# A change to a kernel

A Trainium2 kernel in raw Bass. Each change is traced through the code before it is run; then its result is given, and at the end why.

## The inputs

The reference program's inputs, by name, type and shape:

~~~text
x: float32 [3125, 64]
src: int32 [53125]
dst: int32 [53125]
edge_attr_16: float32 [53125, 16]
L0_gnn_W1: float32 [64, 64]
L0_gnn_b1: float32 [64]
L0_gnn_W2: float32 [64, 64]
L0_gnn_b2: float32 [64]
L0_gnn_gamma: float32 [64]
L0_gnn_beta: float32 [64]
L1_gnn_W1: float32 [64, 256]
L1_gnn_b1: float32 [256]
L1_gnn_W2: float32 [256, 256]
L1_gnn_b2: float32 [256]
L1_gnn_W3: float32 [256, 64]
L1_gnn_b3: float32 [64]
L2_gnn_enc_W: float32 [64, 64]
L2_gnn_enc_b: float32 [64]
L2_gnn_msg_W1: float32 [3, 144, 64]
L2_gnn_msg_b1: float32 [3, 64]
L2_gnn_msg_W2: float32 [3, 64, 64]
L2_gnn_msg_b2: float32 [3, 64]
L2_gnn_gru_Wih: float32 [3, 64, 192]
L2_gnn_gru_Whh: float32 [3, 64, 192]
L2_gnn_gru_bih: float32 [3, 192]
L2_gnn_gru_bhh: float32 [3, 192]
L2_gnn_ro_W1: float32 [64, 64]
L2_gnn_ro_b1: float32 [64]
L2_gnn_ro_W2: float32 [64, 64]
L2_gnn_ro_b2: float32 [64]
L3_gnn_W1: float32 [64, 64]
L3_gnn_a_src1: float32 [64]
L3_gnn_a_dst1: float32 [64]
L3_gnn_b1: float32 [64]
L3_gnn_W2: float32 [64, 64]
L3_gnn_a_src2: float32 [64]
L3_gnn_a_dst2: float32 [64]
L3_gnn_b2: float32 [64]
~~~

## The kernel

This version passes the check below. Parts that the changes do not touch are left out, as marked.

~~~python
from contextlib import ExitStack
import concourse.bass as bass
from concourse import mybir
F32 = mybir.dt.float32
I32 = mybir.dt.int32
ALU = mybir.AluOpType
ACT = mybir.ActivationFunctionType
AX = mybir.AxisListType
P = 128
N, E, D = 3125, 53125, 64
NT = -(-N // P)
NP = NT * P
L = -(-E // P)
COLS, SLOTS = 8, 2
L = -(-L // (COLS * SLOTS)) * COLS * SLOTS
EP = P * L
NG = L // COLS
TRIPS = NG // SLOTS
COUNT_FROM = 6
COUNT_TO = COUNT_FROM + -(-NT // 2)
NTP = -(-NT // 2) * 2
W = D + 1
WG = D + 2
HID = 256
EF = 16
CH = 512
NC = -(-NP // CH)
BN_EPS = LN_EPS = 1e-5
SLOPE = 0.2
BIG = 1e30
NLAYER = 3
ZERO_W = L * D // TRIPS
ZERO_STORES = TRIPS + 3
PARTS = 4
LP = L // PARTS
UNROLL = 5
SKIP = 1 << 20
NORM = [("std", "A"), ("norm", "V")]
PHASES = {
# ... lines 40 to 53 left out
UNFILLED = ("std", "norm", "tanh", "state", "gself", "gexp")
def is_filled(name):
    return not any(u in name for u in UNFILLED)
def wave(phase):
    names = [name for name, _ in PHASES[phase]]
    return [(names[k], step - k) for step in range(NC + len(names) - 1) for k in reversed(range(len(names)))
            if 0 <= step - k < NC]
ORDER = [item for phase in PHASES for item in wave(phase)]
WHO = {name: who for stages in PHASES.values() for name, who in stages}
# ... lines 63 to 66 left out
        FILLED_AT[_name, _c] = _count["P"]
    _count[WHO[_name]] += 1
    DONE_AT[_name, _c] = _count[WHO[_name]]
def tiles(c):
    return range(c * CH // P, min(NT, (c + 1) * CH // P))
def cols(c):
    return slice(c * CH, min(NP, (c + 1) * CH))
class Chain:
    def __init__(self, eng, sem):
        self.eng, self.sem, self.n, self.base = eng, sem, 0, None
    def value(self):
        return self.n if self.base is None else self.base + self.n
    def link(self, ins):
        ins.then_inc(self.sem, 1)
        self.n += 1
        self.eng.wait_ge(self.sem, self.value())
    def loop(self, i, per_trip):
        self.start, self.per_trip = self.n, per_trip
        self.base, self.n = i * per_trip, self.start
    def end(self, trips):
        assert self.n == self.start + self.per_trip, self.n - self.start
        self.base, self.n = None, self.start + trips * self.per_trip
def build(nc, a, out):
    with ExitStack() as ctx:
        ctx.enter_context(nc.allow_non_contiguous_dma(reason="a few columns of one value per partition"))
        def sb(name, shape, dt=F32):
            return ctx.enter_context(nc.sbuf_tensor(name, shape, dt))
        def sem(name):
            return ctx.enter_context(nc.semaphore(name))
        def dram(name, shape, dt=F32):
            return nc.dram_tensor(name, shape, dt, kind="Internal").ap()
# ... lines 98 to 100 left out
        q_at_start = dram("q_at_start", (EP, D))
# ... lines 102 to 105 left out
        big = sb("big", [P, L * WG])
        FM = [big[:, k * NP:(k + 1) * NP] for k in range(8)]
# ... lines 108 to 111 left out
        same = sb("same", [P, L])
# ... lines 113 to 119 left out
        xN = sb("xN", [P, NT, D])
        yN = sb("yN", [P, NT, W])
        gN = sb("gN", [P, NT, WG])
        ringG = sb("ringG", [P, SLOTS, COLS * WG])
        ringQ = sb("ringQ", [P, SLOTS, COLS * D])
        ringE = sb("ringE", [EF, SLOTS, COLS * P])
        idx_s = sb("idx_s", [P, SLOTS, COLS], I32)
# ... lines 127 to 133 left out
        node_f = sb("node_f", [P, NTP])
# ... lines 135 to 137 left out
        first = sb("first", [P, NT])
# ... lines 139 to 169 left out
        w_e = sb("w_e", [EF, NLAYER, D])
# ... lines 171 to 176 left out
        ro1, ro2, c_ro = sb("ro1", [P, D]), sb("ro2", [D, D]), sb("c_ro", [D, 2])
        gw = sb("gw", [D, 2, D])
        g_src, g_dst, g_b = sb("g_src", [P, 2, D]), sb("g_dst", [P, 2, D]), sb("g_b", [P, 2, D])
        ps = ctx.enter_context(nc.psum_tensor("ps", [P, 8, 512], F32))
        src_in, edges_in, x_in, weights_in = sem("src_in"), sem("edges_in"), sem("x_in"), sem("weights_in")
        consts_made = sem("consts_made")
        zero_made, zeros_out = sem("zero_made"), sem("zeros_out")
# ... lines 184 to 189 left out
        pens_ready, pens_turned = sem("pens_ready"), sem("pens_turned")
        filled, done_a, done_v = sem("filled"), sem("done_a"), sem("done_v")
        vchain = sem("vchain")
        staged = sem("staged")
        turn, turn_a = sem("turn"), sem("turn_a")
        gathered = [sem(f"gathered{s}") for s in range(SLOTS)]
        slot_open = [sem(f"slot_open{s}") for s in range(SLOTS)]
        q_in = [sem(f"q_in{s}") for s in range(SLOTS)]
        ef_in = [sem(f"ef_in{s}") for s in range(SLOTS)]
        edge_product = sem("edge_product")
        edge_summed = sem("edge_summed")
        summed = sem("summed")
# ... lines 202 to 205 left out
        q_scattered, q_row_in, q_row_out = sem("q_scattered"), sem("q_row_in"), sem("q_row_out")
# ... lines 207 to 213 left out
        def done(name, c):
            return (done_a if WHO[name] == "A" else done_v), DONE_AT[name, c]
        src_d, dst_d, x_d, ef_d = a["src"], a["dst"], a["x"], a["edge_attr_16"]
        FILL = lambda name, c: (filled, FILLED_AT[name, c])
        STATE = FM[1][D:P]
        pq = FM[6].rearrange("p (t d) -> p t d", t=NT)
        edge_rows = big[:, 3 * NP:3 * NP + NTP * L].bitcast(I32)
        def chunk_of(table, c):
            return table.rearrange("(t p) d -> p t d", p=P)[:, tiles(c).start:tiles(c).stop]
        def chunk(x, c, width=D):
            return x[:, tiles(c).start:tiles(c).stop, 0:width]
# ... lines 225 to 274 left out
            def store_sums(k, start, end):
                with sp.Fori(start, end) as i:
                    for s in range(SLOTS):
                        sp.wait_ge(summed, i * SLOTS + k * NG + s + 1)
                        sp.dma_start(sums_g[:, bass.ds((i * SLOTS + s) * COLS * D, COLS * D)],
                                     ringG[:, s, 0:COLS * D]).then_inc(slot_open[s], 16)
# ... lines 281 to 325 left out
        def _(pool):
            def made(ins, n):
                ins.then_inc(consts_made, 1)
                pool.wait_ge(consts_made, n)
# ... lines 330 to 336 left out
            def gather(out_ap, table, index):
                return pool.indirect_dma_start(out=out_ap, out_offset=None, in_=table,
                                               in_offset=bass.IndirectOffsetOnAxis(ap=index, axis=0))
            def scatter(table, index, in_ap):
                return pool.indirect_dma_start(out=table, out_offset=bass.IndirectOffsetOnAxis(ap=index, axis=0),
                                               in_=in_ap, in_offset=None, bounds_check=EP - 1, oob_is_err=False)
            def gather_pass(k, width, start=0, end=TRIPS):
                table = x_d if k == 0 else tab[k][:, :]
                if k:
                    pool.wait_ge(table_out, 16 * NC * k)
                with pool.Fori(start, end) as i:
                    for s in range(SLOTS):
                        pool.wait_ge(staged, i * SLOTS + k * NG + s + 1)
                        pool.sem_inc(turn, 1)
                        for u in range(COLS):
                            gather(ringG[:, s, u * width:(u + 1) * width], table,
                                   idx_s[:, s, u:u + 1]).then_inc(gathered[s], 16)
            def gather_sums(k):
                if k < 5:
                    for s in range(SLOTS):
                        pool.wait_ge(slot_open[s], 16 * ((k + 1) * TRIPS + 1))
                else:
                    pool.wait_ge(weighted_out, 16 * PARTS * (k - 4))
                source, width = (sums, D) if k < 5 else (sums_w, WG)
                for c in range(NC):
                    for t in tiles(c):
                        gather(gN[:, t, 0:width], source[:, :], end_i[:, t:t + 1]).then_inc(sums_in[c], 16)
# ... lines 364 to 399 left out
        def _(act):
            def stage_indices(k, i, s):
                act.wait_ge(slot_open[s], (i + (k * TRIPS + 1)) * 16)
                act.sem_inc(turn_a, 1)
                nc.scalar.copy(idx_s[:, s, :], src_i[:, bass.ds((i * SLOTS + s) * COLS, COLS)]).then_inc(staged, 1)
            def load_edges(l, i, s):
                act.wait_ge(edge_summed, i * SLOTS + l * NG + s + 1)
                act.dma_start(ringQ[:, s, :], q_g[:, bass.ds((i * SLOTS + s) * COLS * D, COLS * D)]
                              ).then_inc(q_in[s], 16)
                act.dma_start(ringE[:, s, :], ef_d[:, bass.ds((i * SLOTS + s) * COLS * P, COLS * P)]
                              ).then_inc(ef_in[s], 16)
            def drain(out_ap, in_ap, fn, bias=0.0):
                return nc.scalar.activation(out_ap, in_ap, fn, bias=bias)
            def run_wave(phase, work):
                for name, c in wave(phase):
                    if WHO[name] == "A":
                        if is_filled(name):
                            act.wait_ge(*FILL(name, c))
                        work[name](c, cols(c)).then_inc(done_a, 1)
            def bank(c, lo=0, hi=D):
                n = cols(c)
                return ps[lo:hi, c, 0:n.stop - n.start]
            def turn_to(array, rows=D):
                return lambda c, n: drain(array[0:rows, n], bank(c, 0, rows), ACT.Copy)
            def std(prev):
                def go(c, n):
                    act.wait_ge(*done(prev, c))
                    t = tiles(c)
                    return drain(rstd[:, t.start:t.stop], stat[:, t.start:t.stop], ACT.Sqrt)
                return go
            for s in range(SLOTS):
                act.sem_inc(slot_open[s], 16)
            act.sem_inc(edge_summed, SLOTS)
            act.wait_ge(src_in, 16)
            for s in range(SLOTS):
                stage_indices(0, 0, s)
            act.wait_ge(zero_made, 1)
            act.dma_start(ad_g, FM[0][:, 0:2 * L]).then_inc(zeros_out, 16)
            act.dma_start(sums[EP:EP + 1, :], FM[0][0:1, 0:D]).then_inc(zeros_out, 16)
            act.dma_start(sums_w[EP:EP + 1, :], FM[0][0:1, 0:WG]).then_inc(zeros_out, 16)
            act.dma_start(q_g[:, 0:ZERO_W], FM[0][:, 0:ZERO_W]).then_inc(zeros_out, 16)
            with act.Fori(1, TRIPS) as i:
# ... lines 442 to 446 left out
            run_wave("gin0", {
                "l0_T": turn_to(FM[0]),
                "l0_w1": lambda c, n: drain(FM[1][0:D, n], bank(c), ACT.Relu, c0[:, 0:1]),
                "l0_w2": lambda c, n: drain(FM[2][0:D, n], bank(c), ACT.Identity, c0[:, 1:2])})
            act.wait_ge(bn_scale_ready, 1)
            nc.scalar.activation(bn[:, 3:4], bn[:, 2:3], ACT.Sqrt).then_inc(bn_done, 1)
            act.wait_ge(bn_scale_ready, 2)
            nc.scalar.activation(FM[1][0:D, :], FM[2][0:D, :], ACT.Relu, bias=c0[:, 3:4],
                                 scale=bn[:, 5:6]).then_inc(bn_done, 1)
            run_wave("gin0_end", {"l0_std": std("l0_back")})
            with act.Fori(0, TRIPS) as i:
                for s in range(SLOTS):
                    stage_indices(1, i, s)
            run_wave("gin1", {
                "l1_T": turn_to(FM[0]),
                "l1_w1a": lambda c, n: drain(FM[1][:, n], bank(c, 0, P), ACT.Relu, c1[:, 0:1]),
# ... lines 463 to 467 left out
                "l2_T": turn_to(FM[0]),
                "enc": lambda c, n: drain(STATE[:, n], bank(c, D, P), ACT.Identity, enc_b[D:P])})
            for l in range(NLAYER):
                for s in range(SLOTS):
                    stage_indices(2 + l, 0, s)
                act.wait_ge(q_row_out, 16 * (l + 1))
                for s in range(SLOTS):
                    load_edges(l, 0, s)
                with act.Fori(1, TRIPS) as i:
                    for s in range(SLOTS):
                        stage_indices(2 + l, i, s)
                        load_edges(l, i, s)
                def gates(c, n, l=l):
                    drain(FM[4][D:P, n], bank(c), ACT.Sigmoid, b_z[0:D, l, 0:1])
                    return drain(FM[3][D:P, n], bank(c, D, P), ACT.Sigmoid, b_r[D:P, l, 0:1])
                def new_value(c, n, l=l):
                    act.wait_ge(*done(f"cell{l}", c))
                    return drain(FM[5][D:P, n], FM[5][D:P, n], ACT.Tanh, b_n[D:P, l, 0:1])
                run_wave(f"gru{l}", {
# ... lines 487 to 489 left out
                    "ro2": lambda c, n: drain(FM[3][0:D, n], bank(c), ACT.Identity, c_ro[:, 1:2]),
                    "l2_std": std("l2_back"), "gT0": turn_to(FM[0])})
            for l in range(2):
                with act.Fori(0, TRIPS) as i:
                    for s in range(SLOTS):
                        stage_indices(5 + l, i, s)
                act.wait_ge(gap_ready, l + 1)
                nc.scalar.activation(wgt[:], wgt[:], ACT.Exp).then_inc(weights_ready, 1)
                def self_weight(c, n, l=l):
                    act.wait_ge(*done(f"gself{l}", c))
                    t = tiles(c)
                    return drain(self_w[:, t.start:t.stop], self_w[:, t.start:t.stop], ACT.Exp)
                run_wave(f"gat{l}", {f"gexp{l}": self_weight, "gT1": turn_to(FM[0]), "l3_std": std("gcarry1")})
        @block.vector
        def _(v):
            chain = Chain(v, vchain)
            link = chain.link
            def wide(value, width=D):
                return value.unsqueeze(2).to_broadcast([P, value.shape[1], width])
            def leaky(out_ap, in_ap):
                return v.scalar_tensor_tensor(out_ap, in_ap, SLOPE, in_ap, ALU.mult, ALU.max)
            def banked(c, width=D):
                return ps[:, c, :].rearrange("p (t d) -> p t d", d=P)[:, 0:len(tiles(c)), 0:width]
            def run_wave(phase, work):
                for name, c in wave(phase):
                    if WHO[name] == "V":
                        work[name](c).then_inc(done_v, 1)
                        v.wait_ge(*done(name, c))
            v.memset(FM[0], 0.0).then_inc(zero_made, 1)
            link(v.memset(carry[:], 0.0))
            link(v.memset(carry_q[:], 0.0))
            v.wait_ge(edges_in, 5 * 16)
            link(v.tensor_copy(dst_f[:], dst_i[:]))
            link(v.memset(same[:, 0:1], 0.0))
            link(v.tensor_tensor(same[:, 1:L], dst_f[:, 1:L], dst_f[:, 0:L - 1], ALU.is_equal))
            v.wait_ge(consts_made, 6)
            link(v.tensor_copy(FM[2], FM[1].bitcast(I32)))
            v.tensor_scalar(spans[:], FM[2], dst_f[:, 0:1], None, ALU.is_gt).then_inc(rows_before, 1)
            link(v.tensor_copy(node_f[:], node_i[:]))
            link(v.tensor_copy(tail[:], tail_i[:]))
# ... lines 530 to 535 left out
            v.wait_ge(counts_ready, 1)
            link(v.tensor_scalar(edge_row[:, 0:NT], ps[:, 7, 0:NT], -1.0, 0.0, ALU.add, ALU.max))
            v.tensor_copy(edge_row_i[:], edge_row[:]).then_inc(edge_rows_ready, 1)
            def sum_columns(s, i, rows):
                for u in range(COLS):
                    now = rows[:, u * D:(u + 1) * D]
                    prev = carry[:] if u == 0 else rows[:, (u - 1) * D:u * D]
                    link(v.scalar_tensor_tensor(now, prev, same[:, bass.ds((i * SLOTS + s) * COLS + u, 1)], now,
                                                ALU.mult, ALU.add))
            def sum_group(k, s, i):
                rows = ringG[:, s, 0:COLS * D]
                sum_columns(s, i, rows)
                v.tensor_copy(carry[:], rows[:, (COLS - 1) * D:]).then_inc(summed, 1)
                v.wait_ge(summed, i * SLOTS + k * NG + s + 1)
            def sum_pass(k, start=0, end=TRIPS, counting=False):
                with v.Fori(start, end) as i:
                    chain.loop(i - start, SLOTS * (COLS + 2 * counting))
                    for s in range(SLOTS):
                        v.wait_ge(gathered[s], (i + (k * TRIPS + 1)) * 16 * COLS)
                        sum_group(k, s, i)
                        if counting:
                            t = (i - start) * SLOTS + s
                            link(v.tensor_scalar(logit[:], edge_rows[:, bass.ds(t * L, L)], 1.0, None, ALU.mult))
                            link(v.tensor_scalar(wgt[:], logit[:], node_f[:, bass.ds(t, 1)], 0.0, ALU.is_lt, ALU.add,
                                                 accum_out=count[:, bass.ds(t, 1)]))
                    chain.end(end - start)
            def message_pass(k, l):
                with v.Fori(0, TRIPS) as i:
                    chain.loop(i, SLOTS * (2 * COLS + 3))
                    for s in range(SLOTS):
                        v.wait_ge(q_in[s], (i + (l * TRIPS + 1)) * 16)
                        q, rows = ringQ[:, s, :], ringG[:, s, 0:COLS * D]
                        for u in range(COLS):
                            now = q[:, u * D:(u + 1) * D]
                            prev = carry_q[:] if u == 0 else q[:, (u - 1) * D:u * D]
                            link(v.scalar_tensor_tensor(now, prev, same[:, bass.ds((i * SLOTS + s) * COLS + u, 1)],
                                                        now, ALU.mult, ALU.add))
                        link(v.tensor_copy(carry_q[:], q[:, (COLS - 1) * D:]))
                        v.wait_ge(edge_product, i * SLOTS + l * NG + s + 1)
                        link(v.tensor_tensor(q, ps[:, 6 + s, :], q, ALU.add))
                        v.wait_ge(gathered[s], (i + (k * TRIPS + 1)) * 16 * COLS)
                        v.tensor_tensor(rows, rows, q, ALU.add).then_inc(edge_summed, 1)
                        v.wait_ge(edge_summed, i * SLOTS + l * NG + SLOTS + s + 1)
                        link(v.tensor_scalar(rows, rows, 0.0, None, ALU.max))
                        sum_group(k, s, i)
                    chain.end(TRIPS)
            def variance(c):
                y, t = chunk(yN, c), tiles(c)
                sq = chunk(FM[7][:, 0:NT * D].rearrange("p (t d) -> p t d", d=D), c)
                st = stat[:, t.start:t.stop]
                link(v.tensor_reduce(st, y, AX.X, ALU.add))
                link(v.tensor_scalar(st, st, 1.0 / D, None, ALU.mult))
                link(v.tensor_tensor(y, y, wide(st), ALU.subtract))
                link(v.tensor_tensor(sq, y, y, ALU.mult))
                link(v.tensor_reduce(st, sq, AX.X, ALU.add))
                return v.tensor_scalar(st, st, 1.0 / D, LN_EPS, ALU.mult, ALU.add)
            def norm(prefix, dst):
                def go(c):
                    t = tiles(c)
                    v.wait_ge(*done(prefix + "_std", c))
                    r = rstd[:, t.start:t.stop]
                    link(v.reciprocal(r, r))
                    return v.tensor_tensor(chunk(dst, c), chunk(yN, c), wide(r), ALU.mult)
                return go
            def back(name):
                def go(c):
                    v.wait_ge(*FILL(name, c))
                    link(v.tensor_tensor(chunk(yN, c), chunk(xN, c), banked(c), ALU.add))
                    return variance(c)
                return go
            def node_sums(name, k, extra):
                def go(c):
                    v.wait_ge(sums_in[c], 16 * len(tiles(c)) * (k + 1))
                    v.wait_ge(*FILL(name, c))
                    link(v.tensor_tensor(chunk(yN, c), chunk(gN, c), banked(c), ALU.add))
                    return extra(c)
                return go
            def add_x(c):
                return v.tensor_tensor(chunk(yN, c), chunk(yN, c), chunk(xN, c), ALU.add)
            def message_table(l):
                def go(c):
                    v.wait_ge(*FILL(f"pq{l}", c))
                    return v.tensor_tensor(chunk(pq, c, P), banked(c, P), b_pq[:, l, :].unsqueeze(1).to_broadcast(
                        [P, len(tiles(c)), P]), ALU.add)
                return go
# ... lines 621 to 665 left out
            link(v.reciprocal(bn[:, 4:5], bn[:, 3:4]))
            v.tensor_tensor(bn[:, 5:6], bn[:, 4:5], c0[:, 2:3], ALU.mult).then_inc(bn_scale_ready, 1)
            run_wave("gin0_end", {"l0_back": back("l0_back"), "l0_norm": norm("l0", xN)})
            sum_pass(1)
            v.wait_ge(table_out, 16 * NC)
            run_wave("gin1", {"l1_carry": node_sums("l1_carry", 1, add_x), "l1_back": back("l1_back"),
                              "l1_norm": norm("l1", xN), "pq0": message_table(0)})
# ... lines 673 to 685 left out
                    return v.tensor_copy(g[:, :, 0], logits[:, :, 1])
                return go
            for l in range(NLAYER):
                message_pass(2 + l, l)
                def count_edges(c):
                    t = tiles(c)
                    return v.tensor_copy(yN[:, t.start:t.stop, D], deg[:, t.start:t.stop])
                def cell(c, l=l):
                    v.wait_ge(*FILL(f"cell{l}", c))
                    v.wait_ge(*done(f"rz{l}", c))
                    n = cols(c)
                    w, x = n.stop - n.start, FM[5][D:P, n]
                    link(v.scalar_tensor_tensor(x, ps[D:P, c, 0:w], b_n[D:P, l, 1:2], FM[3][D:P, n], ALU.add,
                                                ALU.mult))
                    return v.tensor_tensor(x, x, ps[0:D, c, 0:w], ALU.add)
                def state(c, l=l):
                    v.wait_ge(*done(f"tanh{l}", c))
                    n = cols(c)
                    h, x = STATE[:, n], FM[5][D:P, n]
                    link(v.tensor_tensor(h, h, x, ALU.subtract))
                    link(v.tensor_tensor(h, h, FM[4][D:P, n], ALU.mult))
                    return v.tensor_tensor(h, h, x, ALU.add)
# ... lines 708 to 711 left out
            for l in range(2):
                k = 5 + l
                with v.Fori(0, TRIPS) as i:
                    for s in range(SLOTS):
                        v.wait_ge(gathered[s], (i + (k * TRIPS + 1)) * 16 * COLS)
                        v.tensor_scalar(big[:, bass.ds((i * SLOTS + s) * COLS * WG, COLS * WG)], ringG[:, s, :], 1.0,
                                        None, ALU.mult).then_inc(slot_open[s], 16)
                for s in range(SLOTS):
                    v.wait_ge(slot_open[s], 16 * ((k + 1) * TRIPS + 1))
                link(v.tensor_copy(logit[:], every[:, :, 0]))
                v.wait_ge(ad_in, 16 * (l + 1))
# ... lines 723 to 764 left out
                def self_gap(c, k=k):
                    v.wait_ge(sums_in[c], 16 * len(tiles(c)) * (k + 1))
                    t = slice(tiles(c).start, tiles(c).stop)
                    link(v.tensor_scalar(tmp[:, t], has[:, t], BIG, -BIG, ALU.mult, ALU.add))
                    link(v.tensor_tensor(tmp[:, t], tmp[:, t], gN[:, t, 0], ALU.add))
                    link(v.tensor_tensor(tmp[:, t], tmp[:, t], self_s[:, t], ALU.max))
                    return v.tensor_tensor(self_w[:, t], self_s[:, t], tmp[:, t], ALU.subtract)
# ... lines 772 to 792 left out
        def _(pe):
# ... lines 794 to 802 left out
            def run_wave(phase, work):
                names = [name for name, _ in PHASES[phase]]
                for name, c in wave(phase):
                    if is_filled(name):
                        k = names.index(name)
                        if k:
                            pe.wait_ge(*done(names[k - 1], c))
                        work[name](c).then_inc(filled, 1)
            def carries(tails, width=D):
                def go(c):
                    for j, t in enumerate(tiles(c)):
                        mm = pe.matmul(ps[:, c, j * P:j * P + width], spans[:, t * P:(t + 1) * P], tails,
                                       start=True, stop=True)
                    return mm
                return go
            def turn(source, width=D):
                def go(c):
                    for j, t in enumerate(tiles(c)):
                        mm = pe.transpose(ps[0:width, c, j * P:(j + 1) * P], source[:, t, 0:width], ident[:])
                    return mm
                return go
            def turn_back(source):
                def go(c):
                    for j, t in enumerate(tiles(c)):
                        mm = pe.transpose(ps[:, c, j * P:j * P + D], source[0:D, t * P:(t + 1) * P], ident[0:D, 0:D])
                    return mm
                return go
            def product(pairs, rows=D):
                def go(c):
                    n = cols(c)
                    for q, (wt, x) in enumerate(pairs):
                        mm = pe.matmul(ps[0:rows, c, 0:n.stop - n.start], wt, x[:, n], start=(q == 0),
                                       stop=(q == len(pairs) - 1))
                    return mm
                return go
            def node_product(x, wt, width):
                def go(c):
                    for j, t in enumerate(tiles(c)):
                        mm = pe.matmul(ps[:, c, j * P:j * P + width], x[:, t * P:(t + 1) * P], wt, start=True,
                                       stop=True)
                    return mm
                return go
            pe.wait_ge(summed, NG)
            run_wave("gin0", {"l0_carry": carries(carry[:]), "l0_T": turn(yN),
                              "l0_w1": product([(w01[:], FM[0][0:D])]), "l0_w2": product([(w02[:], FM[1][0:D])])})
            pe.wait_ge(bn_done, 2)
            run_wave("gin0_end", {"l0_back": turn_back(FM[1])})
            pe.wait_ge(summed, 2 * NG)
            run_wave("gin1", {
                "l1_carry": carries(carry[:]), "l1_T": turn(yN),
                "l1_w1a": product([(w11[:, 0:P], FM[0][0:D])], P), "l1_w1b": product([(w11[:, P:HID], FM[0][0:D])], P),
# ... lines 854 to 857 left out
                "pq0": node_product(STATE, w_pq[D:P, 0, :], 2 * D)})
            for l in range(NLAYER):
                pe.wait_ge(*done(f"pq{l}", NC - 1))
                with pe.Fori(0, TRIPS) as i:
                    for s in range(SLOTS):
                        pe.wait_ge(ef_in[s], (i + (l * TRIPS + 1)) * 16)
                        for u in range(COLS):
                            mm = pe.matmul(ps[:, 6 + s, u * D:(u + 1) * D], ringE[:, s, u * P:(u + 1) * P],
                                           w_e[:, l, :], start=True, stop=True)
                        mm.then_inc(edge_product, 1)
                pe.wait_ge(summed, (3 + l) * NG)
                work = {f"carry{l}": carries(carry[:]), f"T{l}": turn(yN, W),
                        f"agg{l}": product([(w_m2[:, l, :], FM[0][0:W])]),
# ... lines 871 to 887 left out
_LAID_OUT = ("x", "src", "dst", "edge_attr_16")
def kernel(**inputs):
# ... lines 890 to 893 left out
    arrays = {k: np.ascontiguousarray(v) for k, v in inputs.items() if k not in _LAID_OUT}
    x, src, dst, ef = (np.asarray(inputs[k]) for k in _LAID_OUT)
    arrays["x"] = np.concatenate([x, np.zeros((NP - N, D), x.dtype)])
    arrays["src"] = np.concatenate([src, np.zeros(EP - E, src.dtype)]).reshape(P, L)
    arrays["dst"] = np.concatenate([dst, np.full(EP - E, N, dst.dtype)]).reshape(P, L)
    arrays["none"] = np.full((1, 1), -1, dst.dtype)
    padded = np.concatenate([ef, np.zeros((EP - E, EF), ef.dtype)]).reshape(P, L, EF)
    arrays["edge_attr_16"] = np.ascontiguousarray(padded.transpose(2, 1, 0)).reshape(EF, L * P)
    aps = {k: nc.dram_tensor(f"in_{k}", v.shape, mybir.dt.from_np(v.dtype), kind="ExternalInput").ap()
           for k, v in arrays.items()}
    out = nc.dram_tensor("out_nodes", (N, D), F32, kind="ExternalOutput").ap()
# ... lines 905 to 908 left out
~~~

## The check

Each version is built for the chip and then run in the instruction-level simulator with its race detector on. The run must end, and the outputs must be finite and agree with the reference within bounds. A version can fail by a data race, a semaphore race, a deadlock, NaN or inf, wrong values, a read of memory that it has not written, or a refusal by the build. The simulator fills memory that was never written with NaN and refuses most reads of bytes that still belong to an earlier tile. The race detector takes semaphore waits and drains, with what follows from them, as order. Queue order serves between TensorE's matmuls and transposes, except in the row-tile case below; on another engine it does not order a compute instruction's write after an earlier compute instruction's read, whatever the distance. It also counts as data races, when nothing orders them, two engines on one PSUM bank and 32-partition quadrant, reads included; two matmuls from different row tiles of one tiling mode into one bank and quadrant; and two Pool instructions in which different Q7 cores both read or both write the same 16 partitions, the cores being counted from each operand's start partition. A wait on an engine's compute instruction covers its earlier compute instructions. Most reads of SBUF or PSUM bytes last written under another tensor's name are refused, padding included.

## Change 1, to the kernel above

~~~diff
--- before.py
+++ after.py
@@ -3,6 +3,8 @@
 from concourse import mybir
 F32 = mybir.dt.float32
 I32 = mybir.dt.int32
+I16 = mybir.dt.int16
+BF16 = mybir.dt.bfloat16
 ALU = mybir.AluOpType
 ACT = mybir.ActivationFunctionType
 AX = mybir.AxisListType
@@ -29,6 +31,8 @@
 SLOPE = 0.2
 BIG = 1e30
 NLAYER = 3
+PIECES = 4
+HOT = 4
 ZERO_W = L * D // TRIPS
 ZERO_STORES = TRIPS + 3
 PARTS = 4
@@ -67,6 +71,48 @@
         FILLED_AT[_name, _c] = _count["P"]
     _count[WHO[_name]] += 1
     DONE_AT[_name, _c] = _count[WHO[_name]]
+class Pass:
+    def __init__(self, k, span, step=0):
+        self.k, self.span = k, span
+        self.groups = span // COLS
+        self.bodies = L // span
+        self.hot = list(range(step - 1, span, step)) if step else []
+        self.step, self.u = step, len(self.hot)
+    def hot_in(self, j):
+        return [(b - j * COLS, n) for n, b in enumerate(self.hot) if b // COLS == j]
+    def gathers(self, j, use):
+        return COLS - (len(self.hot_in(j)) if use else 0)
+    def turn(self, i, j):
+        return i * (self.groups // SLOTS) + j // SLOTS
+    def pieces(self, j):
+        per = PIECES // self.groups
+        return range(j * per, (j + 1) * per)
+    def gathered(self, i, j, use):
+        s = j % SLOTS
+        mine = [g for g in range(self.groups) if g % SLOTS == s]
+        first = sum(self.gathers(g, False) for g in mine)
+        each = sum(self.gathers(g, bool(self.hot)) for g in mine)
+        here = sum(self.gathers(g, use) for g in mine if g <= j)
+        before = sum(p.total(s) for p in PASSES[:self.k])
+        return before + here + ((i - 1) * each + first if use else i * first)
+    def total(self, s):
+        mine = [g for g in range(self.groups) if g % SLOTS == s]
+        return sum(self.gathers(g, False) + (self.bodies - 1) * self.gathers(g, bool(self.hot)) for g in mine)
+    def unit(self, i):
+        return i - 1 + sum(p.bodies - 1 for p in PASSES[:self.k] if p.hot)
+    def run(self, eng, body):
+        if not self.hot:
+            with eng.Fori(0, self.bodies) as i:
+                body(i, False, False)
+            return
+        body(0, False, True)
+        with eng.Fori(1, self.bodies - 1) as i:
+            body(i, True, True)
+        body(self.bodies - 1, True, False)
+PASSES = [Pass(0, SLOTS * COLS), Pass(1, SLOTS * COLS, 5), Pass(2, 2 * SLOTS * COLS, COLS),
+          Pass(3, 2 * SLOTS * COLS, COLS), Pass(4, 2 * SLOTS * COLS, COLS), Pass(5, SLOTS * COLS),
+          Pass(6, SLOTS * COLS)]
+PIECE_TILES = [range(NT * j // PIECES, NT * (j + 1) // PIECES) for j in range(PIECES)]
 def tiles(c):
     return range(c * CH // P, min(NT, (c + 1) * CH // P))
 def cols(c):
@@ -177,6 +223,13 @@
         ro1, ro2, c_ro = sb("ro1", [P, D]), sb("ro2", [D, D]), sb("c_ro", [D, 2])
         gw = sb("gw", [D, 2, D])
         g_src, g_dst, g_b = sb("g_src", [P, 2, D]), sb("g_dst", [P, 2, D]), sb("g_b", [P, 2, D])
+        split = FM[0].bitcast(BF16).rearrange("p (t j) -> p t j", t=NT)[:, :, 0:3 * D]
+        hot = big[:, 2 * NP:4 * NP].bitcast(BF16).rearrange("p (t e) -> p t e", t=NT)
+        parts = FM[4][:, 0:HOT * 3 * D]
+        part_sum = FM[4][:, HOT * 3 * D:HOT * 4 * D]
+        rest = FM[5][:, 0:NT * D].rearrange("p (t d) -> p t d", d=D)
+        src_all = FM[7][:, 0:HOT * P].bitcast(I32)
+        src_hot = FM[7][:, HOT * P:HOT * P * 3 // 2].bitcast(I16)
         ps = ctx.enter_context(nc.psum_tensor("ps", [P, 8, 512], F32))
         src_in, edges_in, x_in, weights_in = sem("src_in"), sem("edges_in"), sem("x_in"), sem("weights_in")
         consts_made = sem("consts_made")
@@ -190,8 +243,12 @@
         pens_ready, pens_turned = sem("pens_ready"), sem("pens_turned")
         filled, done_a, done_v = sem("filled"), sem("done_a"), sem("done_v")
         vchain = sem("vchain")
+        split_ready = sem("split_ready")
+        src_all_in, src_hot_ready = sem("src_all_in"), sem("src_hot_ready")
+        hot_ready, hot_used = sem("hot_ready"), sem("hot_used")
+        parts_ready, parts_used = sem("parts_ready"), sem("parts_used")
         staged = sem("staged")
-        turn, turn_a = sem("turn"), sem("turn_a")
+        turn, turn_a, turn_v = sem("turn"), sem("turn_a"), sem("turn_v")
         gathered = [sem(f"gathered{s}") for s in range(SLOTS)]
         slot_open = [sem(f"slot_open{s}") for s in range(SLOTS)]
         q_in = [sem(f"q_in{s}") for s in range(SLOTS)]
@@ -344,13 +401,21 @@
                 table = x_d if k == 0 else tab[k][:, :]
                 if k:
                     pool.wait_ge(table_out, 16 * NC * k)
-                with pool.Fori(start, end) as i:
-                    for s in range(SLOTS):
-                        pool.wait_ge(staged, i * SLOTS + k * NG + s + 1)
+                way = PASSES[k]
+                def body(i, use, make):
+                    for j in range(way.groups):
+                        s = j % SLOTS
+                        pool.wait_ge(staged, i * way.groups + k * NG + j + 1)
                         pool.sem_inc(turn, 1)
                         for u in range(COLS):
-                            gather(ringG[:, s, u * width:(u + 1) * width], table,
-                                   idx_s[:, s, u:u + 1]).then_inc(gathered[s], 16)
+                            if not (use and j * COLS + u in way.hot):
+                                gather(ringG[:, s, u * width:(u + 1) * width], table,
+                                       idx_s[:, s, u:u + 1]).then_inc(gathered[s], 16)
+                if k:
+                    way.run(pool, body)
+                else:
+                    with pool.Fori(start, end) as i:
+                        body(i, False, False)
             def gather_sums(k):
                 if k < 5:
                     for s in range(SLOTS):
@@ -408,6 +473,40 @@
                               ).then_inc(q_in[s], 16)
                 act.dma_start(ringE[:, s, :], ef_d[:, bass.ds((i * SLOTS + s) * COLS * P, COLS * P)]
                               ).then_inc(ef_in[s], 16)
+            def load_sources(way, i):
+                act.wait_ge(src_hot_ready, way.unit(i) + 1)
+                act.dma_start(src_all[:, 0:way.u * P].rearrange("p (b e) -> p b e", e=P),
+                              a["src_columns"][bass.ds(i * way.span + way.step - 1, way.u, way.step), :]
+                              .partition_broadcast(P)).then_inc(src_all_in, 16)
+            def unit_work(way, i, use, make):
+                if make:
+                    n = way.unit(i + 1)
+                    act.wait_ge(src_all_in, (n + 1) * 16)
+                    act.wait_ge(hot_ready, (n + 1) * PIECES)
+                    act.sem_inc(turn_a, 1)
+                    nc.scalar.copy(src_hot[:, 0:way.u * P], src_all[:, 0:way.u * P]).then_inc(src_hot_ready, 1)
+                if use:
+                    n = way.unit(i)
+                    act.wait_ge(hot_used, (n + 2) * PIECES)
+                    act.wait_ge(parts_used, n + 1)
+                    nc.scalar.copy(parts[:, 0:way.u * 3 * D].rearrange("p (u j) -> p u j", j=3 * D),
+                                   ps[:, 0:way.u, 0:3 * D]).then_inc(parts_ready, 1)
+            def act_pass(k, edges=None):
+                way = PASSES[k]
+                def body(i, use, make):
+                    if make:
+                        load_sources(way, i + 1)
+                    for j in range(way.groups):
+                        s = j % SLOTS
+                        group = i * way.groups + j
+                        stage_indices(k, i * (way.groups // SLOTS) + j // SLOTS, s)
+                        if edges is not None:
+                            if isinstance(i, int) and i + j == 0:
+                                act.wait_ge(q_row_out, 16 * (edges + 1))
+                            load_edges(edges, i * (way.groups // SLOTS) + j // SLOTS, s)
+                        if j == 0:
+                            unit_work(way, i, use, make)
+                way.run(act, body)
             def drain(out_ap, in_ap, fn, bias=0.0):
                 return nc.scalar.activation(out_ap, in_ap, fn, bias=bias)
             def run_wave(phase, work):
@@ -430,6 +529,8 @@
             for s in range(SLOTS):
                 act.sem_inc(slot_open[s], 16)
             act.sem_inc(edge_summed, SLOTS)
+            act.sem_inc(src_hot_ready, 1)
+            act.sem_inc(parts_ready, 1)
             act.wait_ge(src_in, 16)
             for s in range(SLOTS):
                 stage_indices(0, 0, s)
@@ -454,9 +555,7 @@
             nc.scalar.activation(FM[1][0:D, :], FM[2][0:D, :], ACT.Relu, bias=c0[:, 3:4],
                                  scale=bn[:, 5:6]).then_inc(bn_done, 1)
             run_wave("gin0_end", {"l0_std": std("l0_back")})
-            with act.Fori(0, TRIPS) as i:
-                for s in range(SLOTS):
-                    stage_indices(1, i, s)
+            act_pass(1)
             run_wave("gin1", {
                 "l1_T": turn_to(FM[0]),
                 "l1_w1a": lambda c, n: drain(FM[1][:, n], bank(c, 0, P), ACT.Relu, c1[:, 0:1]),
@@ -468,15 +567,7 @@
                 "l2_T": turn_to(FM[0]),
                 "enc": lambda c, n: drain(STATE[:, n], bank(c, D, P), ACT.Identity, enc_b[D:P])})
             for l in range(NLAYER):
-                for s in range(SLOTS):
-                    stage_indices(2 + l, 0, s)
-                act.wait_ge(q_row_out, 16 * (l + 1))
-                for s in range(SLOTS):
-                    load_edges(l, 0, s)
-                with act.Fori(1, TRIPS) as i:
-                    for s in range(SLOTS):
-                        stage_indices(2 + l, i, s)
-                        load_edges(l, i, s)
+                act_pass(2 + l, l)
                 def gates(c, n, l=l):
                     drain(FM[4][D:P, n], bank(c), ACT.Sigmoid, b_z[0:D, l, 0:1])
                     return drain(FM[3][D:P, n], bank(c, D, P), ACT.Sigmoid, b_r[D:P, l, 0:1])
@@ -490,9 +581,7 @@
                     "ro2": lambda c, n: drain(FM[3][0:D, n], bank(c), ACT.Identity, c_ro[:, 1:2]),
                     "l2_std": std("l2_back"), "gT0": turn_to(FM[0])})
             for l in range(2):
-                with act.Fori(0, TRIPS) as i:
-                    for s in range(SLOTS):
-                        stage_indices(5 + l, i, s)
+                act_pass(5 + l)
                 act.wait_ge(gap_ready, l + 1)
                 nc.scalar.activation(wgt[:], wgt[:], ACT.Exp).then_inc(weights_ready, 1)
                 def self_weight(c, n, l=l):
@@ -518,6 +607,8 @@
             v.memset(FM[0], 0.0).then_inc(zero_made, 1)
             link(v.memset(carry[:], 0.0))
             link(v.memset(carry_q[:], 0.0))
+            v.sem_inc(hot_ready, PIECES)
+            v.sem_inc(parts_used, 1)
             v.wait_ge(edges_in, 5 * 16)
             link(v.tensor_copy(dst_f[:], dst_i[:]))
             link(v.memset(same[:, 0:1], 0.0))
@@ -536,49 +627,103 @@
             v.wait_ge(counts_ready, 1)
             link(v.tensor_scalar(edge_row[:, 0:NT], ps[:, 7, 0:NT], -1.0, 0.0, ALU.add, ALU.max))
             v.tensor_copy(edge_row_i[:], edge_row[:]).then_inc(edge_rows_ready, 1)
-            def sum_columns(s, i, rows):
+            def sum_columns(group, rows):
                 for u in range(COLS):
                     now = rows[:, u * D:(u + 1) * D]
                     prev = carry[:] if u == 0 else rows[:, (u - 1) * D:u * D]
-                    link(v.scalar_tensor_tensor(now, prev, same[:, bass.ds((i * SLOTS + s) * COLS + u, 1)], now,
+                    link(v.scalar_tensor_tensor(now, prev, same[:, bass.ds(group * COLS + u, 1)], now,
                                                 ALU.mult, ALU.add))
-            def sum_group(k, s, i):
+            def split_table(k, table):
+                link(v.tensor_copy(split[:, :, 0:D], table))
+                link(v.tensor_tensor(rest, table, split[:, :, 0:D], ALU.subtract))
+                link(v.tensor_copy(split[:, :, D:2 * D], rest))
+                v.tensor_tensor(split[:, :, 2 * D:], rest, split[:, :, D:2 * D], ALU.subtract).then_inc(split_ready, 1)
+            def make_pieces(way, i, j):
+                n = way.unit(i)
+                for q in way.pieces(j):
+                    v.wait_ge(src_hot_ready, n + 2)
+                    v.wait_ge(hot_used, n * PIECES + q + 1)
+                    v.sem_inc(turn_v, 1)
+                    for t in PIECE_TILES[q]:
+                        ins = v.tensor_scalar(hot[:, t, 0:way.u * P], src_hot[:, 0:way.u * P], node_f[:, t:t + 1],
+                                              None, ALU.is_equal)
+                    ins.then_inc(hot_ready, 1)
+            def take_products(way, i, j, s):
+                part = parts[:, 0:way.u * 3 * D].rearrange("p (u k d) -> p u k d", k=3, d=D)
+                both = part_sum[:, 0:way.u * D].rearrange("p (u d) -> p u d", d=D)
+                if way.hot_in(j) and way.hot_in(j)[0][1] == 0:
+                    v.wait_ge(parts_ready, way.unit(i) + 2)
+                    v.sem_inc(turn_v, 1)
+                    link(v.tensor_tensor(both, part[:, :, 2], part[:, :, 1], ALU.add))
+                for u, n in way.hot_in(j):
+                    link(v.tensor_tensor(ringG[:, s, u * D:(u + 1) * D], both[:, n], part[:, n, 0], ALU.add))
+                if way.hot_in(j) and way.hot_in(j)[-1][1] == way.u - 1:
+                    v.sem_inc(parts_used, 1)
+            def sum_group(k, s, group):
                 rows = ringG[:, s, 0:COLS * D]
-                sum_columns(s, i, rows)
+                sum_columns(group, rows)
                 v.tensor_copy(carry[:], rows[:, (COLS - 1) * D:]).then_inc(summed, 1)
-                v.wait_ge(summed, i * SLOTS + k * NG + s + 1)
+                v.wait_ge(summed, group + (k * NG + 1))
             def sum_pass(k, start=0, end=TRIPS, counting=False):
                 with v.Fori(start, end) as i:
                     chain.loop(i - start, SLOTS * (COLS + 2 * counting))
                     for s in range(SLOTS):
                         v.wait_ge(gathered[s], (i + (k * TRIPS + 1)) * 16 * COLS)
-                        sum_group(k, s, i)
+                        sum_group(k, s, i * SLOTS + s)
                         if counting:
                             t = (i - start) * SLOTS + s
                             link(v.tensor_scalar(logit[:], edge_rows[:, bass.ds(t * L, L)], 1.0, None, ALU.mult))
                             link(v.tensor_scalar(wgt[:], logit[:], node_f[:, bass.ds(t, 1)], 0.0, ALU.is_lt, ALU.add,
                                                  accum_out=count[:, bass.ds(t, 1)]))
                     chain.end(end - start)
+            def pooled_pass(k):
+                way = PASSES[k]
+                def body(i, use, make):
+                    links = way.groups * COLS + (1 + way.u if use else 0)
+                    if not isinstance(i, int):
+                        chain.loop(i - 1, links)
+                    for j in range(way.groups):
+                        s = j % SLOTS
+                        v.wait_ge(gathered[s], way.gathered(i, j, use) * 16)
+                        if use:
+                            take_products(way, i, j, s)
+                        sum_group(k, s, i * way.groups + j)
+                        if make:
+                            make_pieces(way, i + 1, j)
+                    if not isinstance(i, int):
+                        chain.end(way.bodies - 2)
+                way.run(v, body)
             def message_pass(k, l):
-                with v.Fori(0, TRIPS) as i:
-                    chain.loop(i, SLOTS * (2 * COLS + 3))
-                    for s in range(SLOTS):
-                        v.wait_ge(q_in[s], (i + (l * TRIPS + 1)) * 16)
+                way = PASSES[k]
+                def body(i, use, make):
+                    links = way.groups * (2 * COLS + 3) + (1 + way.u if use else 0)
+                    if not isinstance(i, int):
+                        chain.loop(i - 1, links)
+                    for j in range(way.groups):
+                        s, turn = j % SLOTS, way.turn(i, j)
+                        group = i * way.groups + j
+                        v.wait_ge(q_in[s], (turn + (l * TRIPS + 1)) * 16)
                         q, rows = ringQ[:, s, :], ringG[:, s, 0:COLS * D]
                         for u in range(COLS):
                             now = q[:, u * D:(u + 1) * D]
                             prev = carry_q[:] if u == 0 else q[:, (u - 1) * D:u * D]
-                            link(v.scalar_tensor_tensor(now, prev, same[:, bass.ds((i * SLOTS + s) * COLS + u, 1)],
-                                                        now, ALU.mult, ALU.add))
+                            link(v.scalar_tensor_tensor(now, prev, same[:, bass.ds(group * COLS + u, 1)], now,
+                                                        ALU.mult, ALU.add))
                         link(v.tensor_copy(carry_q[:], q[:, (COLS - 1) * D:]))
-                        v.wait_ge(edge_product, i * SLOTS + l * NG + s + 1)
+                        v.wait_ge(edge_product, group + (l * NG + 1))
                         link(v.tensor_tensor(q, ps[:, 6 + s, :], q, ALU.add))
-                        v.wait_ge(gathered[s], (i + (k * TRIPS + 1)) * 16 * COLS)
+                        v.wait_ge(gathered[s], way.gathered(i, j, use) * 16)
+                        if use:
+                            take_products(way, i, j, s)
                         v.tensor_tensor(rows, rows, q, ALU.add).then_inc(edge_summed, 1)
-                        v.wait_ge(edge_summed, i * SLOTS + l * NG + SLOTS + s + 1)
+                        v.wait_ge(edge_summed, group + (l * NG + SLOTS + 1))
                         link(v.tensor_scalar(rows, rows, 0.0, None, ALU.max))
-                        sum_group(k, s, i)
-                    chain.end(TRIPS)
+                        sum_group(k, s, group)
+                        if make:
+                            make_pieces(way, i + 1, j)
+                    if not isinstance(i, int):
+                        chain.end(way.bodies - 2)
+                way.run(v, body)
             def variance(c):
                 y, t = chunk(yN, c), tiles(c)
                 sq = chunk(FM[7][:, 0:NT * D].rearrange("p (t d) -> p t d", d=D), c)
@@ -666,7 +811,8 @@
             link(v.reciprocal(bn[:, 4:5], bn[:, 3:4]))
             v.tensor_tensor(bn[:, 5:6], bn[:, 4:5], c0[:, 2:3], ALU.mult).then_inc(bn_scale_ready, 1)
             run_wave("gin0_end", {"l0_back": back("l0_back"), "l0_norm": norm("l0", xN)})
-            sum_pass(1)
+            split_table(1, xN[:])
+            pooled_pass(1)
             v.wait_ge(table_out, 16 * NC)
             run_wave("gin1", {"l1_carry": node_sums("l1_carry", 1, add_x), "l1_back": back("l1_back"),
                               "l1_norm": norm("l1", xN), "pq0": message_table(0)})
@@ -686,6 +832,7 @@
                     return v.tensor_copy(g[:, :, 0], logits[:, :, 1])
                 return go
             for l in range(NLAYER):
+                split_table(2 + l, pq[:, :, 0:D])
                 message_pass(2 + l, l)
                 def count_edges(c):
                     t = tiles(c)
@@ -713,7 +860,7 @@
                 k = 5 + l
                 with v.Fori(0, TRIPS) as i:
                     for s in range(SLOTS):
-                        v.wait_ge(gathered[s], (i + (k * TRIPS + 1)) * 16 * COLS)
+                        v.wait_ge(gathered[s], PASSES[k].gathered(i, s, False) * 16)
                         v.tensor_scalar(big[:, bass.ds((i * SLOTS + s) * COLS * WG, COLS * WG)], ringG[:, s, :], 1.0,
                                         None, ALU.mult).then_inc(slot_open[s], 16)
                 for s in range(SLOTS):
@@ -842,11 +989,40 @@
                                        stop=True)
                     return mm
                 return go
+            def multiply_piece(way, i, q):
+                n = way.unit(i)
+                if q == 0:
+                    pe.wait_ge(parts_ready, n + 1)
+                pe.wait_ge(hot_ready, (n + 1) * PIECES + q + 1)
+                for t in PIECE_TILES[q]:
+                    for u in range(way.u):
+                        mm = pe.matmul(ps[:, u, 0:3 * D], hot[:, t, u * P:(u + 1) * P],
+                                       split[:, t], start=(t == 0), stop=(t == NT - 1))
+                mm.then_inc(hot_used, 1)
+            def pe_pass(k, l=None):
+                way = PASSES[k]
+                pe.wait_ge(split_ready, k)
+                def body(i, use, make):
+                    for j in range(way.groups):
+                        s = j % SLOTS
+                        if l is not None:
+                            pe.wait_ge(ef_in[s], (way.turn(i, j) + (l * TRIPS + 1)) * 16)
+                            for u in range(COLS):
+                                mm = pe.matmul(ps[:, 6 + s, u * D:(u + 1) * D], ringE[:, s, u * P:(u + 1) * P],
+                                               w_e[:, l, :], start=True, stop=True)
+                            mm.then_inc(edge_product, 1)
+                        if make:
+                            for q in way.pieces(j):
+                                multiply_piece(way, i + 1, q)
+                way.run(pe, body)
+                pe.wait_ge(parts_ready, way.unit(way.bodies - 1) + 2)
+            pe.sem_inc(hot_used, PIECES)
             pe.wait_ge(summed, NG)
             run_wave("gin0", {"l0_carry": carries(carry[:]), "l0_T": turn(yN),
                               "l0_w1": product([(w01[:], FM[0][0:D])]), "l0_w2": product([(w02[:], FM[1][0:D])])})
             pe.wait_ge(bn_done, 2)
             run_wave("gin0_end", {"l0_back": turn_back(FM[1])})
+            pe_pass(1)
             pe.wait_ge(summed, 2 * NG)
             run_wave("gin1", {
                 "l1_carry": carries(carry[:]), "l1_T": turn(yN),
@@ -858,13 +1034,7 @@
                 "pq0": node_product(STATE, w_pq[D:P, 0, :], 2 * D)})
             for l in range(NLAYER):
                 pe.wait_ge(*done(f"pq{l}", NC - 1))
-                with pe.Fori(0, TRIPS) as i:
-                    for s in range(SLOTS):
-                        pe.wait_ge(ef_in[s], (i + (l * TRIPS + 1)) * 16)
-                        for u in range(COLS):
-                            mm = pe.matmul(ps[:, 6 + s, u * D:(u + 1) * D], ringE[:, s, u * P:(u + 1) * P],
-                                           w_e[:, l, :], start=True, stop=True)
-                        mm.then_inc(edge_product, 1)
+                pe_pass(2 + l, l)
                 pe.wait_ge(summed, (3 + l) * NG)
                 work = {f"carry{l}": carries(carry[:]), f"T{l}": turn(yN, W),
                         f"agg{l}": product([(w_m2[:, l, :], FM[0][0:W])]),
@@ -897,6 +1067,7 @@
     arrays["src"] = np.concatenate([src, np.zeros(EP - E, src.dtype)]).reshape(P, L)
     arrays["dst"] = np.concatenate([dst, np.full(EP - E, N, dst.dtype)]).reshape(P, L)
     arrays["none"] = np.full((1, 1), -1, dst.dtype)
+    arrays["src_columns"] = np.ascontiguousarray(arrays["src"].T)
     padded = np.concatenate([ef, np.zeros((EP - E, EF), ef.dtype)]).reshape(P, L, EF)
     arrays["edge_attr_16"] = np.ascontiguousarray(padded.transpose(2, 1, 0)).reshape(EF, L * P)
     aps = {k: nc.dram_tensor(f"in_{k}", v.shape, mybir.dt.from_np(v.dtype), kind="ExternalInput").ap()
~~~

### Trace

1. The diff, hunk by hunk.
 - I16 and BF16 names; PIECES=4, HOT=4.
 - `Pass` and `PASSES`: hot columns, counts for `gathered`, unit numbers; PIECE_TILES over 25 tiles.
 - Views in `big`: `split` (FM[0]), `hot` (FM[2], FM[3]), `parts` and `part_sum` (FM[4]), `rest` (FM[5]), `src_all` and `src_hot` (FM[7]).
 - Eight new semaphores.
 - Pool: from body 1 on, hot columns are no longer gathered in passes 1 to 4.
 - ACT: `load_sources`, `unit_work`, `act_pass`, initial increments; the staging loops are replaced.
 - V: initial increments, `split_table`, `make_pieces`, `take_products`, `pooled_pass`, a new `message_pass`, a new `gathered` wait for passes 5 and 6.
 - PE: `multiply_piece` and `pe_pass` on banks 0 to 3, beside the edge products on 6 and 7.
 - Input `src_columns`, [416, 128].

2. Constants and shapes. NT=25, NP=3200, L=416, NG=52, TRIPS=26, NC=7. Pass 1: span 16, 2 groups, 26 bodies, hot [4, 9, 14], u=3. Passes 2 to 4: span 32, 4 groups, 13 bodies, hot [7, 15, 23, 31], u=4. FM[0] as bf16 is 6400 = 25*256, and 192 of each 256 are used. `hot` is 12800 = 25*512 bf16, exactly 4*128 per tile. `parts` ends at 768 and `part_sum` at 1024. `src_all` takes words 0 to 511 of FM[7], `src_hot` the next 256 words as 512 int16. No views overlap, and STATE (FM[1]) and `pq` (FM[6]) stay untouched.

3. Are the operands legal? The matmul takes bf16 [128,128] and bf16 [128,192] from SBUF into 192 fp32 of one bank. ACT reads `ps[:, 0:u, 0:192]` across banks and writes fp32 SBUF. V compares int16 with an fp32 [P,1] scalar and writes bf16 to SBUF. Source ids up to 3124 fit int16. Nothing writes a narrow element to PSUM.

4. `src_columns` rows: pass 1, i=25 gives 404, 409, 414; pass 2, i=12 gives 391, 399, 407, 415. The last lies inside 416. Row c holds src[p,c] over p, so output partition e of product u is edge e of hot column u, which is the ringG column V writes.

5. `gathered` counts. Pass 0 gives 26*8=208 per slot. In pass 1 slot 0 gets 8 in body 0, then 7; slot 1 gets 8, then 6. Body 1, j=1: 208+8+6 by the formula, and Pool issues 8 and then 6. In pass 2 slot 0 holds groups 0 and 2: body 0 adds 16, later bodies 14. Body 1, j=2 adds 16+14, equal to the issues. For passes 5 and 6 `i * first` is 8i. Every wait asks for all DMAs in flight on that slot, since the next group needs `slot_open`.

6. Chain links. Pass 1 with use: 2*8+1+3=20, and the body links 16, one `both`, three columns. Message body: 4*19+5=81; each group links 8+1+1+1+8=19. The loop starts at 1 with `chain.loop(i - 1, links)` and ends with `bodies - 2` trips, 24 or 11. The first and last bodies run on plain numbers.

7. Units. Pass 1: 0 to 24. Pass 2: 25 to 36. Pass 3: 37 to 48. Pass 4: 49 to 60.
 - V writes piece q of unit n after `hot_used >= 4n+q+1`. With 4 at the start, PE reaches that after piece q of unit n-1.
 - PE waits `hot_ready >= 4(n+1)+q+1`, reached by V's piece q of unit n.
 - ACT writes `src_hot` of unit n after `hot_ready >= 4(n+1)`, so V has read unit n-1.
 - The next load waits `src_hot_ready >= n+1`, so the last copy out of `src_all` is complete.
 - ACT drains after `hot_used >= 4(n+2)`: all four pieces of unit n.
 - `parts_used >= n+1` is V's release of unit n-1. That sequencer increment stands behind a `link` wait, so V's reads are complete.

8. Can this deadlock? Pass 1, body 0: ACT loads unit 0, stages slot 0, copies `src_hot` (`hot_ready` 4 at start), stages slot 1. V sums both groups and makes pieces 0 to 3; PE multiplies them with `parts_ready` 1. Body 1: ACT loads unit 1, stages slot 0, waits `hot_ready` 8 and `hot_used` 8, drains, `parts_ready` 2. V at j=0 waits for 2, takes the products, and makes unit 1 pieces after `src_hot_ready` 3. PE's unit 1 waits for `parts_ready` 2. Nobody waits on a later item.

9. Message pass 2. Body 0: `src_hot_ready >= 26`, which is 1+25. Then stage, `q_row_out`, edges, copy with `hot_ready >= 104` = 4+100. Body 1, j=0: `load_edges` at turn 2 waits `edge_summed >= 5`, two initial plus groups 0 to 2. ACT then waits `hot_ready >= 108`, V's piece 3 in body 0, group 3, whose indices and edges were issued earlier. V's `parts_ready >= 27` comes from that `unit_work`. Last body, unit 36: `parts_ready` 38 = 1+37, which PE awaits on leaving. Staging slot 1 after `q_row_out` matters only if the row store depended on slot 1; a Pool scatter inside its gather loop would be needed, and `gather_pass` has none.

10. PSUM. Could PE write banks 0 to 3 while V still reads a wave? `hot_ready` for the pass's first unit comes after V's whole previous wave, each step awaited by `v.wait_ge(*done(name, c))`. Could ACT read while PE starts the next unit? q == 0 waits `parts_ready >= n+1`. The Trainium skill's PSUM page says `first_mm` clears only its own bank and quadrants, so edge products on 6 and 7 leave the open groups on 0 to 3 alone. K=16 and K=128 matmuls use different banks.

11. Overwrites of aliased bytes.
 - FM[0]: before `split_table`, V's fill waits for `l0_back` or `pq` cover PE's reads. Afterwards ACT drains `T` only behind a `filled` of PE, itself behind the multiplications.
 - FM[7]: V's `variance` writes it; `std` on ACT waits for every chunk before the first load.
 - V's reads of `src_hot` come before later `link` waits, which cover them.
 - FM[5]: the last `split` subtraction reads `rest` without a V wait, but later links stand before any rewrite.
 - FM[4]: ACT's gates come after `summed`, PE and `filled`.
 Hidden wave stages may use FM[7] too; the printed ones show only `variance`.

12. ringG: V writes the hot columns after `gathered[s]`, which implies `staged` and so `slot_open`, meaning SP's old store has read the slot. All hot columns are written in bodies 1 and up; body 0 gathers all eight. No column stays stale.

13. Values. The table splits into three bf16 parts, 24 bits together; the one-hot product in fp32 adds zeros, and V sums low parts first. The contraction now covers padding nodes 3125 to 3199, where 0*NaN would spread. Their `x` is zero, LN_EPS keeps the variance above zero, and the drains run over all NP columns, so `xN` and `pq` look finite. `table` is `xN` for pass 1 and `pq[:, :, 0:D]` for the others, gathered at width D.

14. `node_f[:, t:t+1]` must be the plain index t*128+p. The making of its source `node_i` is left out. The strict `is_lt` use suits a plain index, though it does not prove it.

15. Weighing. No printed line gives a race, a cycle or a wrong count. The riskiest new access is V rewriting `hot` while PE multiplies it, closed by `v.wait_ge(hot_used, n * PIECES + q + 1)`. Remaining risk is the unseen making of `node_i`, unseen users of the FM views, and the builder's handling of the narrowing bitcasts and stepped `ds`. The expectation is a pass.

Verdict before the run: it passes the check (chance of passing: 77 in 100).

### Result

The version passed the check.

## Why change 1 passed

A near version failed with a data race:

~~~text
RaceCondition: Single-core race (core 0)
READ(q_at_start) without proper synchronization with prior op WRITE(q_at_start) that updates q_scattered to 16, but this READ only waited on q_scattered >= 0. Both are SDMA packets (numbered per (queue, engine) ring, over the whole run, in the order their producers registered them): prior is packet #833 on SWDGE queue 0 (qPoolDynamic) engine 0; current is packets on HWDGE queue of Activation (qActDynamicHW) engines 0,1,2,3,4,5,6,7,8,9,10,11,12,13,14,15 (#55 on engine 0): different DMA queues, and nothing but a waited semaphore orders packets across queues. Remedy: wait the earlier DMA's semaph [cut]
[cut]
~~~

From that version to this one:

~~~diff
--- before.py
+++ after.py
@@ -502,4 +502,6 @@
                         stage_indices(k, i * (way.groups // SLOTS) + j // SLOTS, s)
                         if edges is not None:
+                            if isinstance(i, int) and i + j == 0:
+                                act.wait_ge(q_row_out, 16 * (edges + 1))
                             load_edges(edges, i * (way.groups // SLOTS) + j // SLOTS, s)
                         if j == 0:
~~~

The easiest thing to lose was a wait that went with a removed block. The old message loop held `act.wait_ge(q_row_out, 16 * (l + 1))` ahead of its first `load_edges`, whose `act.dma_start(ringQ[:, s, :], q_g[...])` runs on the Activation queue. `act_pass` replaces that block and is shared with passes that load no edges, so the wait had to be put back by hand. This version does so with `if isinstance(i, int) and i + j == 0:` and `act.wait_ge(q_row_out, 16 * (edges + 1))`. The condition holds once per layer, in body 0 at group 0. The loads for slot 1 and for later bodies follow that wait on the same engine.

The near version lacks exactly these two lines. Its message reports a read of `q_at_start` on `qActDynamicHW` against a write on `qPoolDynamic` that raises `q_scattered` to 16, with only `q_scattered >= 0` known to the reader. The read is likely the first edge load of layer 0. The scatter and the row copies that lead to `q_row_out` are left out of the printed code.

The deciding rule is the message's: across DMA queues only a waited semaphore orders packets. The Trainium skill's DMA page agrees. The new hot-column handshakes also count out, for example `hot_used` at 4n+q+1 before piece q is rewritten.

On a chip. No chip run of this version is shown, and a pass in the simulator leaves that open.

The trace in hindsight. The handshake counts in steps 5 to 9 carried the forecast and recount correctly: 208 gathers per slot after pass 0, 20 and 81 links, units 0 to 60, and `parts_ready` 38 at the end of pass 2. The place the near version exposes got only "Then stage, q_row_out, edges" in step 9. That step asked whether the later staging of slot 1 could deadlock, and never said that the wait keeps the q load behind the scatter; step 15 ranked the `hot` rewrite as riskiest instead. Steps 11 and 14 rested on left-out lines (other users of the FM views, the making of `node_i`, the source of `node_f`), and step 15 left the builder's bitcasts and stepped `ds` open. The pass settles those for this check.

To carry over. When a loop is folded into a shared helper, list each wait of the removed block and find it again ahead of the same DMA. A load on one queue of rows scattered from another needs that waited semaphore.
